# A change to a kernel

A Trainium2 kernel in raw Bass. Each change is traced through the code before it is run; then its result is given, and at the end why.

## The inputs

From the reference program:

~~~python
kernel_name = 'mk_conv_seq_d1_conv_nchw256_r2_398f8d'
_drawn_inputs = setup_inputs
def setup_inputs(seed: int=0):
    np.random.seed(seed)
    _w = jnp.asarray
    def _rec_inputs():
        import jax
        import jax.numpy as jnp
        _gk = jax.random.key(seed)
        x = -0.0002928 + 1 * jax.random.normal(jax.random.fold_in(_gk, 1), (4, 128, 32, 32), jnp.float32)
        return x
    x = _rec_inputs()
    def _L0_conv_setup():
        import jax, jax.numpy as jnp
        import numpy as np
        EPS = 1e-05
        N_GROUPS = 4
        key = jax.random.key(seed)
        ks = jax.random.split(key, 4)
        B, C, H, W = (4, 128, 32, 32)
        x = jax.random.normal(ks[0], (B, C, H, W), dtype=jnp.float32)
        gn_gamma = jnp.ones((C,), dtype=jnp.float32)
        gn_beta = jnp.zeros((C,), dtype=jnp.float32)
        w_qkv = jax.random.normal(ks[1], (3 * C, C), dtype=jnp.float32) / np.sqrt(C)
        b_qkv = jnp.zeros((3 * C,), dtype=jnp.float32)
        w_out = jax.random.normal(ks[2], (C, C), dtype=jnp.float32) / np.sqrt(C)
        b_out = jnp.zeros((C,), dtype=jnp.float32)
        return {'x': x, 'gn_gamma': gn_gamma, 'gn_beta': gn_beta, 'w_qkv': w_qkv, 'b_qkv': b_qkv, 'w_out': w_out, 'b_out': b_out}
    _L0_conv_all = _L0_conv_setup()
    _L0_conv_in = {k: v for k, v in _L0_conv_all.items() if k in ('gn_gamma', 'gn_beta', 'w_qkv', 'b_qkv', 'w_out', 'b_out')}
    del _L0_conv_all
    return {'x': x, 'L0_conv_gn_gamma': _L0_conv_in['gn_gamma'], 'L0_conv_gn_beta': _L0_conv_in['gn_beta'], 'L0_conv_w_qkv': _L0_conv_in['w_qkv'], 'L0_conv_b_qkv': _L0_conv_in['b_qkv'], 'L0_conv_w_out': _L0_conv_in['w_out'], 'L0_conv_b_out': _L0_conv_in['b_out']}
def setup_inputs(seed=0):
    import zlib
    import numpy as np
    out = dict(_drawn_inputs(seed))
    spreads = {'L0_conv_gn_gamma': (1.0, 0.2),
     'L0_conv_gn_beta': (0.0, 0.1),
     'L0_conv_b_qkv': (0.0, 0.1),
     'L0_conv_b_out': (0.0, 0.1)}
    factors = {}
    for name, (base, spread) in spreads.items():
        noise = np.random.default_rng([zlib.crc32(name.encode()), seed]).standard_normal(out[name].shape)
        drawn = base * np.exp(spread * noise) if base else spread * noise
        out[name] = jnp.asarray(drawn.astype(out[name].dtype))
    for name, factor in factors.items():
        out[name] = (out[name] * factor).astype(out[name].dtype)
    return out
~~~

## The kernel

This version passes the check below. Parts that the changes do not touch are left out, as marked.

~~~python
import concourse.bass as bass
from concourse import mybir
from contextlib import ExitStack
def attention_kernel(nc, x, vectors, weights, out):
    fp32 = mybir.dt.float32
    fp32r = mybir.dt.float32r
    ALU = mybir.AluOpType
    ACT = mybir.ActivationFunctionType
    AX = mybir.AxisListType
    BATCHES, C, H, W = x.shape
    N = H * W
    GROUPS = 4
    CG = C // GROUPS
    EPS = 1e-5
    SCALE = float(C) ** -0.5
    HALF = 512
    HALVES = N // HALF
    BLOCKS = N // 128
    QB = HALF // 128
    KT = N // 128
    RING = 4
    FIRST = 128
    SPLIT = 640
    JOBS = 5
    Z0, V0, V1, Z1, V2 = range(JOBS)
    JOB_SLOT = {4: Z0, 5: V0, 6: V1, 7: Z1}
    V_TILES = {V0: (0, 3), V1: (3, 6), V2: (6, 8)}
    V_NO = {V0: 0, V1: 1, V2: 2}
    VW = C + 2
# ... lines 30 to 32 left out
    with ctx:
        def sb(name, shape, dt=fp32):
            return ctx.enter_context(nc.sbuf_tensor(name, shape, dt))
        def ps(name, shape):
            return ctx.enter_context(nc.psum_tensor(name, shape, fp32))
        def sem(name):
            return ctx.enter_context(nc.semaphore(name))
        xs = sb("xs", [C, BATCHES, N])
        vecs = sb("vecs", [C, 6])
        GAMMA, BETA, BQ, BK, BV, BOUT = (vecs[:, i:i + 1] for i in range(6))
        ws = sb("ws", [128, 4, C])
        WQ_T, WK_T, WV, WOUT_T = (ws[:, i, :] for i in range(4))
        blank = sb("blank", [128, 256], fp32r)
        ident = sb("ident", [128, 128])
        ones = sb("ones", [128, 128])
        group_mean = sb("group_mean", [128, 128])
        minus_mean = sb("minus_mean", [128, 128])
        minus_half = sb("minus_half", [128, BATCHES])
        centring = sb("centring", [128, 128])
        wqk = sb("wqk", [128, 2, C])
        fold_hi, fold_lo = sb("fold_hi", [C, C], fp32r), sb("fold_lo", [C, C], fp32r)
        wv_out = sb("wv_out", [C, VW])
        bias_product = sb("bias_product", [C, 1])
        z_bias = sb("z_bias", [C, 1])
# ... lines 57 to 66 left out
        y_hi, y_lo = sb("y_hi", [C, 2, N], fp32r), sb("y_lo", [C, 2, N], fp32r)
        z_hi, z_lo = sb("z_hi", [C, 2, N], fp32r), sb("z_lo", [C, 2, N], fp32r)
# ... lines 69 to 78 left out
        scores = ps("scores", [128, 2, N])
        turned = ps("turned", [128, 2, HALF])
        mixed = ps("mixed", [C, HALF])
        projected = ps("projected", [128, HALF])
        DEV, MINUS_MEAN, VARIANCE = 0, 8, 16
        setup = scores[:, 1, :]
        SET_W, SET_V, SET_OUT, SET_U, SET_S, SET_G, SET_Z = 0, 256, 384, 385, 386, 512, 640
        s_x = [[sem(f"x_loaded_{b}_{h}") for h in range(HALVES if b < 2 else 1)] for b in range(BATCHES)]
        s_w = sem("weights_loaded")
        s_vecs = sem("vectors_loaded")
        s_blank = sem("blank_made")
        s_const = sem("constants_made")
        s_step = sem("dve_step")
# ... lines 92 to 97 left out
        s_norm = sem("norm_ready")
# ... lines 99 to 101 left out
        s_folded = sem("folds_done")
        s_fold_hi = sem("fold_head_ready")
        s_fold_lo = sem("fold_tail_ready")
        s_setup = sem("setup_vectors_ready")
# ... lines 106 to 110 left out
        s_z0 = sem("first_z_pieces_projected")
        s_z0_hi = sem("first_z_head_pieces_ready")
        s_z0_lo = sem("first_z_tail_pieces_ready")
        s_v0 = sem("first_v_projected")
        s_v0_hi = sem("first_v_head_ready")
        s_v0_lo = sem("first_v_tail_ready")
# ... lines 117 to 136 left out
        def after(b, i, k):
            return (b, i + k) if i + k < BLOCKS else (b + 1, i + k - BLOCKS)
        def job_count(b, job):
            return JOBS * (b - 1) + job + 1
        def pt_count(b, i, j):
            return 2 * (BLOCKS * b + i) + j + 1
        @block_ctx.sync
        def _(sp):
            sp.dma_start(xs[:, 0, 0:HALF], x_v[0, :, 0:HALF]).then_inc(s_x[0][0], 16)
            sp.dma_start(ws[:, :, :], weights.rearrange("p (t c) -> p t c", t=4)).then_inc(s_w, 16)
            for h in range(HALVES):
                half = slice(h * HALF, (h + 1) * HALF)
                sp.dma_start(xs[:, 1, half], x_v[1, :, half]).then_inc(s_x[1][h], 16)
            for b in range(2, BATCHES):
                sp.dma_start(xs[:, b, :], x_v[b]).then_inc(s_x[b][0], 16)
            for b in range(BATCHES):
                for g in range(HALVES):
                    sp.wait_ge(s_result, HALVES * b + g + 1)
                    sp.dma_start(out_v[b, :, g * HALF:(g + 1) * HALF], result[:, g, :]).then_inc(s_stored[g], 16)
            for g in range(HALVES):
                sp.wait_ge(s_stored[g], 16 * BATCHES)
        @block_ctx.gpsimd
        def _(pool):
            pool.memset(ident[:, :], 0.0).then_inc(s_const, 1)
            pool.memset(group_mean[:, :], 0.0).then_inc(s_const, 1)
            pool.memset(minus_half[:, :], -0.5).then_inc(s_const, 1)
# ... lines 163 to 169 left out
            pool.wait_ge(s_const, 5 + GROUPS)
            pool.tensor_tensor(centring[:, :], ident[:, :], group_mean[:, :], ALU.subtract).then_inc(s_const, 1)
            pool.tensor_scalar(minus_mean[:, :], group_mean[:, :], -1.0, None, ALU.mult).then_inc(s_const, 1)
            def rstd_of(lo, hi, n):
                pool.wait_ge(s_var_eps, n)
                pool.tensor_tensor(rstd[:, lo:hi], var_eps[:, lo:hi], minus_half[:, lo:hi],
                                   ALU.pow).then_inc(s_rstd, 1)
            def y_tail(b, h):
                half = slice(h * HALF, (h + 1) * HALF)
                pool.wait_ge(s_y, b)
                pool.wait_ge(s_y_hi, b)
                pool.tensor_tensor(y_lo[:, b % 2, half], y[:, b % 2, half], y_hi[:, b % 2, half].bitcast(fp32),
                                   ALU.subtract).then_inc(s_y_lo, 1)
            def normalise(b, i):
                pool.wait_ge(s_inv, BLOCKS * b + i + 1)
                pool.tensor_scalar(probs[:, i % RING, :], probs[:, i % RING, :], inv_sum[:, i:i + 1], 1.0,
                                   ALU.mult, ALU.mult).then_inc(s_probs, 1)
            pool.wait_ge(s_vecs, 16)
            pool.tensor_tensor(bias_product[:, :], BQ, BK, ALU.mult).then_inc(s_bias_product, 1)
            rstd_of(0, 1, 1)
            rest = slice(SPLIT, N)
            pool.wait_ge(s_norm, 1)
            pool.tensor_scalar(y[:, 0, rest], xs[:, 0, rest], norm_a[:, 0:1], norm_b[:, 0:1],
                               ALU.mult, ALU.add).then_inc(s_y0_rest, 1)
            pool.wait_ge(s_y0_rest, 1)
            pool.wait_ge(s_y0_hi, 3)
            pool.tensor_tensor(y_lo[:, 0, rest], y[:, 0, rest], y_hi[:, 0, rest].bitcast(fp32),
                               ALU.subtract).then_inc(s_y0_lo_rest, 1)
            normalise(0, 0)
            normalise(0, 1)
            for b in range(BATCHES):
                for i in range(BLOCKS):
                    behind = 0 < b < BATCHES - 1 and i == 3
                    if behind:
                        y_tail(b + 1, 0)
                    if after(b, i, 2)[0] < BATCHES:
                        normalise(*after(b, i, 2))
                    if behind:
                        y_tail(b + 1, 1)
                    if b == 0 and i == 1:
                        rstd_of(1, 2, 2)
                    if b == 1 and i == 1:
                        rstd_of(2, BATCHES, 3)
                    if b == 0 and i == 2:
                        pool.wait_ge(s_norm, 2)
                        pool.tensor_scalar(y[:, 1, :], xs[:, 1, :], norm_a[:, 1:2], norm_b[:, 1:2],
                                           ALU.mult, ALU.add).then_inc(s_y, 1)
                    if b == 0 and i == 3:
                        y_tail(1, 0)
                        y_tail(1, 1)
        @block_ctx.scalar
        def _(act):
            act.dma_start(xs[:, 0, HALF:N], x_v[0, :, HALF:N]).then_inc(s_x[0][1], 16)
            act.dma_start(vecs[:, :], vectors).then_inc(s_vecs, 16)
            def y_head(b):
                act.wait_ge(s_y, b)
                act.activation(y_hi[:, b % 2, :], y[:, b % 2, :], ACT.Copy).then_inc(s_y_hi, 1)
            def projection_head(b, job):
                act.wait_ge(s_pj, job_count(b, job))
                if job in V_TILES:
                    lo, hi = V_TILES[job]
                    act.activation(v_hi[:, b % 2, lo:hi, :],
                                   projected[:, 0:(hi - lo) * VW].rearrange("p (t c) -> p t c", c=VW)[:, :, 0:C],
                                   ACT.Copy).then_inc(s_pj_hi, 1)
                else:
                    half = slice(0, HALF) if job == Z0 else slice(HALF, N)
                    act.activation(z_hi[:, b % 2, half], projected[:, :], ACT.Identity,
                                   bias=z_bias[:, :]).then_inc(s_pj_hi, 1)
            def exponentials(b, i):
                act.wait_ge(s_shift, BLOCKS * b + i + 1)
                if BLOCKS * b + i >= RING:
                    act.wait_ge(s_turned, 2 * (BLOCKS * b + i - RING + 1))
                act.activation(probs[:, i % RING, :], scores[:, i % 2, :], ACT.Exp,
                               bias=shift[:, i:i + 1], accum_out=row_sum[:, i:i + 1]).then_inc(s_exp, 1)
            def turned_heads(b, i):
                g = i // QB
                if i % QB == 0 and HALVES * b + g >= 2:
                    act.wait_ge(s_mixed, QB * (HALVES * b + g - 1))
                for j in range(2):
                    act.wait_ge(s_turned, pt_count(b, i, j))
                    act.activation(pt_hi[:, g, j * 4:(j + 1) * 4, i % QB * 128:(i % QB + 1) * 128],
                                   turned[:, j, :].rearrange("p (k n) -> p k n", n=128),
                                   ACT.Copy).then_inc(s_pt_hi, 1)
            act.wait_ge(s_w_turned, 1)
            act.activation(wqk[:, :, :], setup[:, SET_W:SET_W + 2 * C].rearrange("p (t c) -> p t c", c=C),
                           ACT.Copy).then_inc(s_wqk, 1)
            act.wait_ge(s_folded, 1)
            act.activation(fold_hi[:, :], setup[:, SET_G:SET_G + C], ACT.Copy, scale=SCALE).then_inc(s_fold_hi, 1)
            act.wait_ge(s_norm, 1)
            for piece in (slice(0, FIRST), slice(FIRST, SPLIT)):
                act.activation(y_hi[:, 0, piece], xs[:, 0, piece], ACT.Identity, scale=norm_a[:, 0:1],
                               bias=norm_b[:, 0:1]).then_inc(s_y0_hi, 1)
            act.wait_ge(s_folded, 1)
            act.activation(z_bias[:, :], setup[:, SET_Z:SET_Z + 1], ACT.Copy, scale=SCALE).then_inc(s_setup, 1)
            act.wait_ge(s_z0, 1)
            act.wait_ge(s_setup, 1)
            act.activation(z_hi[:, 0, 0:FIRST], projected[:, 0:FIRST], ACT.Identity,
                           bias=z_bias[:, :]).then_inc(s_z0_hi, 1)
            act.activation(y_hi[:, 0, SPLIT:N], xs[:, 0, SPLIT:N], ACT.Identity, scale=norm_a[:, 0:1],
                           bias=norm_b[:, 0:1]).then_inc(s_y0_hi, 1)
            act.wait_ge(s_z0, 2)
            act.activation(z_hi[:, 0, FIRST:HALF], turned[:, 0, FIRST:HALF], ACT.Identity,
                           bias=z_bias[:, :]).then_inc(s_z0_hi, 1)
            def first_value_heads(job, bank):
                lo, hi = V_TILES[job]
                act.wait_ge(s_v0, V_NO[job] + 1)
                act.activation(v_hi[:, 0, lo:hi, :],
                               bank[:, 0:(hi - lo) * VW].rearrange("p (t c) -> p t c", c=VW)[:, :, 0:C],
                               ACT.Copy).then_inc(s_v0_hi, 1)
            act.wait_ge(s_folded, 2)
            act.activation(wv_out[:, 0:C], setup[:, SET_V:SET_V + C], ACT.Copy).then_inc(s_setup, 1)
            act.activation(wv_out[:, C:C + 1], setup[:, SET_U:SET_U + 1], ACT.Copy, scale=SCALE).then_inc(s_setup, 1)
            act.activation(bias_score[:, :], setup[:, SET_S:SET_S + 1], ACT.Copy, scale=SCALE).then_inc(s_setup, 1)
            act.activation(out_bias[:, :], setup[:, SET_OUT:SET_OUT + 1], ACT.Identity, bias=BOUT).then_inc(s_setup, 1)
            first_value_heads(V0, turned[:, 1, :])
            exponentials(0, 0)
            act.wait_ge(s_z0, 3)
            act.activation(z_hi[:, 0, HALF:N], mixed[:, :], ACT.Identity, bias=z_bias[:, :]).then_inc(s_z0_hi, 1)
            exponentials(0, 1)
            first_value_heads(V1, projected)
            for b in range(BATCHES):
                last = b + 1 == BATCHES
                for i in range(BLOCKS):
                    turned_heads(b, i)
                    if i == 0 and b > 0:
                        projection_head(b, V2)
                    if i == 0 and b == 0:
                        first_value_heads(V2, projected)
                    if i in JOB_SLOT and not last:
                        projection_head(b + 1, JOB_SLOT[i])
                    if after(b, i, 2)[0] < BATCHES:
                        exponentials(*after(b, i, 2))
                    if i == 2 and not last:
                        y_head(b + 1)
        @block_ctx.vector
        def _(dve):
            steps_done = [0]
            def step(ins):
                steps_done[0] += 1
                ins.then_inc(s_step, 1)
            def half_stats(b, h):
                dve.wait_ge(s_x[b][h if b < 2 else 0], 16)
                step(dve.bn_stats(stats[:, b * HALVES + h, :], xs[:, b, h * HALF:(h + 1) * HALF]))
            def channel_stats(lo, hi):
                dve.wait_ge(s_step, steps_done[0])
                for b in range(lo, hi):
                    dve.bn_aggr(mean_var[:, b, :], stats[:, b * HALVES:(b + 1) * HALVES, :]
                                .rearrange("p a k -> p (a k)")).then_inc(s_means, 1)
            def channel_spreads(lo, hi, matmuls, sums):
                dve.wait_ge(s_gmean, matmuls)
                dve.wait_ge(s_means, hi)
                for b in range(lo, hi):
                    deviation = sums[:, DEV + b:DEV + b + 1]
                    dve.scalar_tensor_tensor(out=spread[:, b:b + 1], in0=deviation, scalar=deviation,
                                             in1=mean_var[:, b, 1:2], op0=ALU.mult, op1=ALU.add).then_inc(s_spread, 1)
            def variances(lo, hi, n, sums):
                dve.wait_ge(s_gvar, n)
                dve.tensor_scalar(var_eps[:, lo:hi], sums[:, VARIANCE + lo:VARIANCE + hi], EPS, None,
                                  ALU.add).then_inc(s_var_eps, 1)
            def coefficients(lo, hi, n, minus_means):
                dve.wait_ge(s_rstd, n)
                dve.wait_ge(s_gmean, 2 * n)
                step(dve.tensor_scalar(norm_a[:, lo:hi], rstd[:, lo:hi], GAMMA, None, ALU.mult))
                dve.wait_ge(s_step, steps_done[0])
                for b in range(lo, hi):
                    dve.scalar_tensor_tensor(out=norm_b[:, b:b + 1],
                                             in0=minus_means[:, MINUS_MEAN + b:MINUS_MEAN + b + 1],
                                             scalar=norm_a[:, b:b + 1], in1=BETA, op0=ALU.mult,
                                             op1=ALU.add).then_inc(s_norm, 1)
            def normalised(b):
                dve.wait_ge(s_norm, b + 1)
                if b >= 2:
                    dve.wait_ge(s_pj, job_count(b - 1, Z0))
                dve.tensor_scalar(y[:, b % 2, :], xs[:, b, :], norm_a[:, b:b + 1], norm_b[:, b:b + 1],
                                  ALU.mult, ALU.add).then_inc(s_y, 1)
            def value_tiles(job, bank):
                lo, hi = V_TILES[job]
                return bank[:, 0:(hi - lo) * VW].rearrange("p (t c) -> p t c", c=VW)
            def key_biases(b, job, bank):
                lo, hi = V_TILES[job]
                dve.tensor_scalar(key_bias[:, b % 2, lo:hi], value_tiles(job, bank)[:, :, C], bias_score[:, :], None,
                                  ALU.add).then_inc(s_key_bias, 1)
            def value_tails(b, job, bank, s_lo):
                lo, hi = V_TILES[job]
                dve.tensor_tensor(v_lo[:, b % 2, lo:hi, :], value_tiles(job, bank)[:, :, 0:C],
                                  v_hi[:, b % 2, lo:hi, :].bitcast(fp32), ALU.subtract).then_inc(s_lo, 1)
            def projection_tail(b, job):
                dve.wait_ge(s_pj_hi, job_count(b, job))
                if job in V_TILES:
                    key_biases(b, job, projected)
                    value_tails(b, job, projected, s_pj_lo)
                else:
                    half = slice(0, HALF) if job == Z0 else slice(HALF, N)
                    dve.scalar_tensor_tensor(out=z_lo[:, b % 2, half], in0=projected[:, :], scalar=z_bias[:, :],
                                             in1=z_hi[:, b % 2, half].bitcast(fp32), op0=ALU.add,
                                             op1=ALU.subtract).then_inc(s_pj_lo, 1)
            def first_z_tail(n, bank, lo, hi):
                dve.wait_ge(s_z0_hi, n)
                dve.scalar_tensor_tensor(out=z_lo[:, 0, lo:hi], in0=bank, scalar=z_bias[:, :],
                                         in1=z_hi[:, 0, lo:hi].bitcast(fp32), op0=ALU.add,
                                         op1=ALU.subtract).then_inc(s_z0_lo, 1)
            def maximum(b, i):
                n = BLOCKS * b + i
                dve.wait_ge(s_scores, n + 1)
                dve.tensor_reduce(neg_max[:, i:i + 1], scores[:, i % 2, :], AX.X, ALU.max,
                                  negate=True).then_inc(s_max, 1)
                bias = key_bias[:, b % 2, i:i + 1]
                if n == 0:
                    dve.wait_ge(s_setup, 5)
                    first_key_biases(V0, turned[:, 1, :])
                dve.wait_ge(s_key_bias, 3 * b + min(i // 3, 2) + 1)
                dve.wait_ge(s_max, n + 1)
                dve.tensor_scalar(shift[:, i:i + 1], neg_max[:, i:i + 1], bias, bias, ALU.subtract,
                                  ALU.add).then_inc(s_shift, 1)
            def inverse_sum(b, i):
                dve.wait_ge(s_exp, BLOCKS * b + i + 1)
                dve.reciprocal(inv_sum[:, i:i + 1], row_sum[:, i:i + 1]).then_inc(s_inv, 1)
            def turned_tails(b, i):
                g = i // QB
                for j in range(2):
                    dve.wait_ge(s_pt_hi, pt_count(b, i, j))
                    to = (slice(None), g, slice(j * 4, (j + 1) * 4), slice(i % QB * 128, (i % QB + 1) * 128))
                    dve.tensor_tensor(pt_lo[to], turned[:, j, :].rearrange("p (k n) -> p k n", n=128),
                                      pt_hi[to].bitcast(fp32), ALU.subtract).then_inc(s_pt_lo, 1)
            def results(b, g, bank):
                dve.wait_ge(s_mixed, QB * (HALVES * b + g + 1))
                if b >= 1:
                    dve.wait_ge(s_stored[g], 16 * b)
                dve.scalar_tensor_tensor(out=result[:, g, :], in0=bank[:, :], scalar=out_bias[:, :],
                                         in1=xs[:, b, g * HALF:(g + 1) * HALF], op0=ALU.add,
                                         op1=ALU.add).then_inc(s_result, 1)
            dve.memset(blank[:, :].bitcast(fp32), 0.0).then_inc(s_blank, 1)
            half_stats(0, 0)
            half_stats(0, 1)
            channel_stats(0, 1)
            channel_spreads(0, 1, 1, projected)
            variances(0, 1, 1, projected)
            dve.wait_ge(s_fold_hi, 1)
            dve.scalar_tensor_tensor(out=fold_lo[:, :], in0=setup[:, SET_G:SET_G + C], scalar=SCALE,
                                     in1=fold_hi[:, :].bitcast(fp32), op0=ALU.mult,
                                     op1=ALU.subtract).then_inc(s_fold_lo, 1)
            dve.wait_ge(s_vecs, 16)
            coefficients(0, 1, 1, mixed)
            dve.wait_ge(s_norm, 1)
            pieces = (slice(0, FIRST), slice(FIRST, SPLIT))
            dve.tensor_scalar(y[:, 0, pieces[0]], xs[:, 0, pieces[0]], norm_a[:, 0:1], norm_b[:, 0:1],
                              ALU.mult, ALU.add).then_inc(s_y0, 1)
            dve.wait_ge(s_y0, 1)
            dve.wait_ge(s_y0_hi, 1)
            dve.tensor_tensor(y_lo[:, 0, pieces[0]], y[:, 0, pieces[0]], y_hi[:, 0, pieces[0]].bitcast(fp32),
                              ALU.subtract).then_inc(s_y0_lo, 1)
            dve.tensor_scalar(y[:, 0, pieces[1]], xs[:, 0, pieces[1]], norm_a[:, 0:1], norm_b[:, 0:1],
                              ALU.mult, ALU.add).then_inc(s_y0, 1)
            dve.wait_ge(s_y0, 2)
            dve.wait_ge(s_y0_hi, 2)
            dve.tensor_tensor(y_lo[:, 0, pieces[1]], y[:, 0, pieces[1]], y_hi[:, 0, pieces[1]].bitcast(fp32),
                              ALU.subtract).then_inc(s_y0_lo, 1)
            dve.wait_ge(s_setup, 1)
            first_z_tail(1, projected[:, 0:FIRST], 0, FIRST)
            half_stats(1, 0)
            first_z_tail(2, turned[:, 0, FIRST:HALF], FIRST, HALF)
            def first_value_tails(job, bank):
                dve.wait_ge(s_v0_hi, V_NO[job] + 1)
                value_tails(0, job, bank, s_v0_lo)
            def first_key_biases(job, bank):
                dve.wait_ge(s_v0_hi, V_NO[job] + 1)
                key_biases(0, job, bank)
            maximum(0, 0)
            maximum(0, 1)
            inverse_sum(0, 0)
            first_value_tails(V0, turned[:, 1, :])
            half_stats(1, 1)
            inverse_sum(0, 1)
            first_z_tail(3, mixed[:, :], HALF, N)
            first_key_biases(V1, projected)
            first_value_tails(V1, projected)
            channel_stats(1, 2)
            for b in range(BATCHES):
                last = b + 1 == BATCHES
                for i in range(BLOCKS):
                    ahead = after(b, i, 2)
                    if ahead[0] < BATCHES:
                        maximum(*ahead)
                    turned_tails(b, i)
                    if i == 0 and b > 0:
                        projection_tail(b, V2)
                    if b == 0 and i == 0:
                        first_key_biases(V2, projected)
                        first_value_tails(V2, projected)
                        channel_spreads(1, 2, 4, mixed)
                    if b == 0 and i == 1:
                        variances(1, 2, 2, mixed)
                    if b == 1 and i == 1:
                        channel_spreads(2, BATCHES, 6, projected)
                    if i in JOB_SLOT and not last:
                        projection_tail(b + 1, JOB_SLOT[i])
                    if i == 7:
                        results(b, 0, mixed)
                    if i == 3 and b > 0:
                        results(b - 1, 1, mixed)
                    if ahead[0] < BATCHES:
                        inverse_sum(*ahead)
                    if b == 0 and i == 2:
                        coefficients(1, 2, 2, mixed)
                    if b == 0 and i >= QB:
                        half_stats(2 + (i - QB) // 2, i % 2)
                        if i == 7:
                            channel_stats(2, BATCHES)
                    if b == 1 and i == 1:
                        variances(2, BATCHES, 3, projected)
# ... lines 480 to 484 left out
        def _(pe):
            def group_means(lo, hi, sums, minus_means):
                pe.wait_ge(s_means, hi)
                pe.matmul(sums[:, DEV + lo:DEV + hi], centring[:, :], mean_var[:, lo:hi, 0],
                          start=True, stop=True).then_inc(s_gmean, 1)
                pe.matmul(minus_means[:, MINUS_MEAN + lo:MINUS_MEAN + hi], minus_mean[:, :],
                          mean_var[:, lo:hi, 0], start=True, stop=True).then_inc(s_gmean, 1)
            def group_variances(lo, hi, sums):
                pe.wait_ge(s_spread, hi)
                pe.matmul(sums[:, VARIANCE + lo:VARIANCE + hi], group_mean[:, :], spread[:, lo:hi],
                          start=True, stop=True).then_inc(s_gvar, 1)
            def values(b, job, bank):
                lo, hi = V_TILES[job]
                for t in range(lo, hi):
                    mm = pe.matmul(bank[:, (t - lo) * VW:(t - lo) * VW + C + 1], y[:, b % 2, t * 128:(t + 1) * 128],
                                   wv_out[:, 0:C + 1], start=True, stop=True)
                return mm
            def projection(b, job):
                if b == 2 and job == Z0:
                    pe.wait_ge(s_norm, BATCHES)
                if job_count(b, job) > 1:
                    pe.wait_ge(s_pj_lo, job_count(b, job) - 1)
                if job in V_TILES:
                    pe.wait_ge(s_y, b)
                    if b == 1 and job == V0:
                        pe.wait_ge(s_v0_lo, 3)
                    mm = values(b, job, projected)
                else:
                    half = slice(0, HALF) if job == Z0 else slice(HALF, N)
                    pe.wait_ge(s_y_lo, HALVES * (b - 1) + (1 if job == Z0 else 2))
                    pe.wait_ge(s_y_hi, b)
                    if b == 1:
                        pe.wait_ge(s_v0_lo, 3)
                    pe.matmul(projected[:, :], fold_hi[:, :], y_hi[:, b % 2, half], start=True, stop=False)
                    pe.matmul(projected[:, :], fold_hi[:, :], y_lo[:, b % 2, half], start=False, stop=False)
                    mm = pe.matmul(projected[:, :], fold_lo[:, :], y_hi[:, b % 2, half], start=False, stop=True)
                mm.then_inc(s_pj, 1)
            halves = [slice(h * HALF, (h + 1) * HALF) for h in range(HALVES)]
            def block_scores(b, i):
                n = BLOCKS * b + i
                if b > 0 and i == 0:
                    pe.wait_ge(s_pj_lo, job_count(b, Z0))
                    pe.wait_ge(s_y_lo, HALVES * b)
                if b > 0 and i == QB:
                    pe.wait_ge(s_pj_lo, job_count(b, Z1))
                if b == 0 and i == QB:
                    pe.wait_ge(s_z0_lo, 3)
                if n >= 2:
                    pe.wait_ge(s_exp, n - 1)
                query = slice(i * 128, (i + 1) * 128)
                to = [scores[:, i % 2, half] for half in halves]
                for h in range(HALVES):
                    pe.matmul(to[h], z_hi[:, b % 2, query], y_hi[:, b % 2, halves[h]], start=True, stop=False)
                    pe.matmul(to[h], z_hi[:, b % 2, query], y_lo[:, b % 2, halves[h]], start=False, stop=False)
                for h in range(HALVES):
                    mm = pe.matmul(to[h], z_lo[:, b % 2, query], y_hi[:, b % 2, halves[h]], start=False, stop=True)
                mm.then_inc(s_scores, 1)
            def turn(b, i):
                pe.wait_ge(s_probs, BLOCKS * b + i + 1)
                for j in range(2):
                    if BLOCKS * b + i > 0:
                        pe.wait_ge(s_pt_lo, pt_count(b, i, j) - 2)
                    for k in range(4):
                        key = (j * 4 + k) * 128
                        mm = pe.transpose(turned[:, j, k * 128:(k + 1) * 128],
                                          probs[:, i % RING, key:key + 128], ident[:, :])
                    mm.then_inc(s_turned, 1)
            def mix(b, g, chunk, bank):
                group = HALVES * b + g
                if chunk == 0 and bank is mixed:
                    if group > 0:
                        pe.wait_ge(s_result, group)
                    else:
                        pe.wait_ge(s_norm, 2)
                        pe.wait_ge(s_z0_lo, 3)
                if chunk % 2 == 0:
                    pe.wait_ge(s_pt_lo, pt_count(b, QB * g + QB - 1, chunk // 2))
                if chunk == 0 and g == 0:
                    if b > 0:
                        pe.wait_ge(s_pj_lo, job_count(b, V2))
                    else:
                        pe.wait_ge(s_v0_lo, 3)
                for k in range(2 * chunk, 2 * chunk + 2):
                    v = (slice(None), b % 2, k, slice(None))
                    pe.matmul(bank[:, :], v_hi[v], pt_hi[:, g, k, :], start=(k == 0), stop=False)
                    pe.matmul(bank[:, :], v_hi[v], pt_lo[:, g, k, :], start=False, stop=False)
                    mm = pe.matmul(bank[:, :], v_lo[v], pt_hi[:, g, k, :], start=False, stop=(k == KT - 1))
                mm.then_inc(s_mixed, 1)
            def keep_warm(count):
                for _ in range(count):
                    pe.matmul(scores[:, 0, 0:128], ident[:, :], ident[:, :], start=True, stop=True)
            pe.wait_ge(s_blank, 1)
            for k in range(16):
                rows = slice(k % 4 * 32, k % 4 * 32 + 32)
                pe.matmul(scores[:, k % 4 // 2, k % 2 * HALF:k % 2 * HALF + 128], blank[rows, 0:128],
                          blank[rows, 0:128], start=True, stop=True)
            for k in range(10):
                pe.matmul(scores[:, 0, 0:256], blank[:, 0:128], blank[:, :], start=True, stop=True)
            pe.wait_ge(s_const, 7 + GROUPS)
            keep_warm(3)
            pe.wait_ge(s_w, 16)
            pe.transpose(setup[:, SET_W:SET_W + C], WQ_T, ident[:, :])
            pe.transpose(setup[:, SET_W + C:SET_W + 2 * C], WK_T, ident[:, :]).then_inc(s_w_turned, 1)
            group_means(0, 1, projected, mixed)
            group_variances(0, 1, projected)
            pe.wait_ge(s_wqk, 1)
            pe.matmul(setup[:, SET_G:SET_G + C], wqk[:, 0, :], wqk[:, 1, :], start=True, stop=True)
            pe.wait_ge(s_vecs, 16)
            pe.matmul(setup[:, SET_Z:SET_Z + 1], wqk[:, 1, :], BQ, start=True, stop=True).then_inc(s_folded, 1)
            pe.matmul(setup[:, SET_U:SET_U + 1], wqk[:, 0, :], BK, start=True, stop=True)
            pe.matmul(setup[:, SET_V:SET_V + C], WV, WOUT_T, start=True, stop=True)
            pe.matmul(setup[:, SET_OUT:SET_OUT + 1], WOUT_T, BV, start=True, stop=True)
            pe.wait_ge(s_bias_product, 1)
            pe.matmul(setup[:, SET_S:SET_S + 1], ones[:, :], bias_product[:, :], start=True, stop=True).then_inc(s_folded, 1)
            keep_warm(2)
            first = slice(0, FIRST)
            left = slice(FIRST, HALF)
            pe.wait_ge(s_norm, 1)
            pe.wait_ge(s_fold_hi, 1)
            pe.wait_ge(s_fold_lo, 1)
            pe.wait_ge(s_y0_hi, 1)
            pe.matmul(projected[:, first], fold_hi[:, :], y_hi[:, 0, first], start=True, stop=False)
            pe.matmul(projected[:, first], fold_lo[:, :], y_hi[:, 0, first], start=False, stop=False)
            pe.wait_ge(s_y0_lo, 1)
            pe.matmul(projected[:, first], fold_hi[:, :], y_lo[:, 0, first], start=False, stop=True).then_inc(s_z0, 1)
            pe.wait_ge(s_y0_hi, 2)
            pe.matmul(turned[:, 0, left], fold_hi[:, :], y_hi[:, 0, left], start=True, stop=False)
            pe.matmul(turned[:, 0, left], fold_lo[:, :], y_hi[:, 0, left], start=False, stop=False)
            to = [scores[:, 0, half] for half in halves]
            pe.wait_ge(s_z0_hi, 1)
            pe.matmul(to[0], z_hi[:, 0, first], y_hi[:, 0, halves[0]], start=True, stop=False)
            pe.wait_ge(s_y0_lo, 2)
            pe.matmul(turned[:, 0, left], fold_hi[:, :], y_lo[:, 0, left], start=False, stop=True).then_inc(s_z0, 1)
            pe.matmul(to[0], z_hi[:, 0, first], y_lo[:, 0, halves[0]], start=False, stop=False)
            pe.wait_ge(s_y0_hi, 3)
            pe.matmul(to[1], z_hi[:, 0, first], y_hi[:, 0, halves[1]], start=True, stop=False)
            pe.wait_ge(s_z0_lo, 1)
            pe.matmul(to[0], z_lo[:, 0, first], y_hi[:, 0, halves[0]], start=False, stop=True)
            pe.matmul(to[1], z_lo[:, 0, first], y_hi[:, 0, halves[1]], start=False, stop=False)
            pe.wait_ge(s_y0_lo_rest, 1)
            pe.matmul(to[1], z_hi[:, 0, first], y_lo[:, 0, halves[1]], start=False, stop=True).then_inc(s_scores, 1)
            pe.wait_ge(s_setup, 5)
            values(0, V0, turned[:, 1, :]).then_inc(s_v0, 1)
            pe.wait_ge(s_z0_lo, 2)
            block_scores(0, 1)
            pe.matmul(mixed[:, :], fold_hi[:, :], y_hi[:, 0, halves[1]], start=True, stop=False)
            pe.matmul(mixed[:, :], fold_hi[:, :], y_lo[:, 0, halves[1]], start=False, stop=False)
            pe.matmul(mixed[:, :], fold_lo[:, :], y_hi[:, 0, halves[1]], start=False, stop=True).then_inc(s_z0, 1)
            pe.wait_ge(s_y0_rest, 1)
            values(0, V1, projected).then_inc(s_v0, 1)
            for b in range(BATCHES):
                last = b + 1 == BATCHES
                for i in range(BLOCKS):
                    ahead = after(b, i, 2)
                    if ahead[0] < BATCHES:
                        block_scores(*ahead)
                    if b == 0 and i == 0:
                        pe.wait_ge(s_v0_lo, 1)
                    turn(b, i)
                    if b == 0 and i == 0:
                        pe.wait_ge(s_v0_lo, 2)
                        values(0, V2, projected).then_inc(s_v0, 1)
                    if b == 0 and i == 0:
                        pe.wait_ge(s_z0_lo, 3)
                        group_means(1, 2, mixed, mixed)
                    if b == 0 and i == 1:
                        group_variances(1, 2, mixed)
                    if i == 0 and b > 0:
                        projection(b, V2)
                    if i in JOB_SLOT and not last:
                        projection(b + 1, JOB_SLOT[i])
                    if i >= QB:
                        mix(b, 0, i - QB, mixed)
                    elif b > 0:
                        mix(b - 1, 1, i, mixed)
                    if b == 1 and i == 0:
                        pe.wait_ge(s_pj_lo, job_count(1, V2))
                        group_means(2, BATCHES, projected, projected)
                    if b == 1 and i == 1:
# ... lines 664 to 666 left out
_N = 'L0_conv_'
def kernel(**inputs):
# ... lines 669 to 682 left out
    for name, a in (("x", x), ("vectors", vectors), ("weights", weights)):
        arrays[f"in_{name}_dram"] = a
        args.append(nc.dram_tensor(f"in_{name}_dram", a.shape, _mybir.dt.from_np(a.dtype), kind="ExternalInput").ap())
    args.append(nc.dram_tensor("out_0_dram", x.shape, _mybir.dt.float32, kind="ExternalOutput").ap())
# ... lines 687 to 690 left out
~~~

## The check

Each version is built for the chip and then run in the instruction-level simulator with its race detector on. The run must end, and the outputs must be finite and agree with the reference within bounds. A version can fail by a data race, a semaphore race, a deadlock, NaN or inf, wrong values, a read of memory that it has not written, or a refusal by the build. The simulator fills memory that was never written with NaN and refuses most reads of bytes that still belong to an earlier tile.

## Change 1, to the kernel above

~~~diff
--- before.py
+++ after.py
@@ -42,7 +42,7 @@
         GAMMA, BETA, BQ, BK, BV, BOUT = (vecs[:, i:i + 1] for i in range(6))
         ws = sb("ws", [128, 4, C])
         WQ_T, WK_T, WV, WOUT_T = (ws[:, i, :] for i in range(4))
-        blank = sb("blank", [128, 256], fp32r)
+        blank = sb("blank", [128, 128])
         ident = sb("ident", [128, 128])
         ones = sb("ones", [128, 128])
         group_mean = sb("group_mean", [128, 128])
@@ -196,6 +196,7 @@
             pool.tensor_tensor(y_lo[:, 0, rest], y[:, 0, rest], y_hi[:, 0, rest].bitcast(fp32),
                                ALU.subtract).then_inc(s_y0_lo_rest, 1)
             normalise(0, 0)
+            rstd_of(1, 2, 2)
             normalise(0, 1)
             for b in range(BATCHES):
                 for i in range(BLOCKS):
@@ -206,17 +207,14 @@
                         normalise(*after(b, i, 2))
                     if behind:
                         y_tail(b + 1, 1)
-                    if b == 0 and i == 1:
-                        rstd_of(1, 2, 2)
                     if b == 1 and i == 1:
                         rstd_of(2, BATCHES, 3)
-                    if b == 0 and i == 2:
+                    if b == 0 and i == 0:
                         pool.wait_ge(s_norm, 2)
                         pool.tensor_scalar(y[:, 1, :], xs[:, 1, :], norm_a[:, 1:2], norm_b[:, 1:2],
                                            ALU.mult, ALU.add).then_inc(s_y, 1)
-                    if b == 0 and i == 3:
-                        y_tail(1, 0)
-                        y_tail(1, 1)
+                    if b == 0 and i in (2, 3):
+                        y_tail(1, i - 2)
         @block_ctx.scalar
         def _(act):
             act.dma_start(xs[:, 0, HALF:N], x_v[0, :, HALF:N]).then_inc(s_x[0][1], 16)
@@ -284,17 +282,17 @@
             first_value_heads(V0, turned[:, 1, :])
             exponentials(0, 0)
             act.wait_ge(s_z0, 3)
-            act.activation(z_hi[:, 0, HALF:N], mixed[:, :], ACT.Identity, bias=z_bias[:, :]).then_inc(s_z0_hi, 1)
+            act.activation(z_hi[:, 0, HALF:N], projected[:, :], ACT.Identity,
+                           bias=z_bias[:, :]).then_inc(s_z0_hi, 1)
             exponentials(0, 1)
-            first_value_heads(V1, projected)
             for b in range(BATCHES):
                 last = b + 1 == BATCHES
                 for i in range(BLOCKS):
                     turned_heads(b, i)
                     if i == 0 and b > 0:
                         projection_head(b, V2)
-                    if i == 0 and b == 0:
-                        first_value_heads(V2, projected)
+                    if b == 0 and i in (0, 1):
+                        first_value_heads((V1, V2)[i], (mixed, projected)[i])
                     if i in JOB_SLOT and not last:
                         projection_head(b + 1, JOB_SLOT[i])
                     if after(b, i, 2)[0] < BATCHES:
@@ -398,22 +396,23 @@
                 dve.scalar_tensor_tensor(out=result[:, g, :], in0=bank[:, :], scalar=out_bias[:, :],
                                          in1=xs[:, b, g * HALF:(g + 1) * HALF], op0=ALU.add,
                                          op1=ALU.add).then_inc(s_result, 1)
-            dve.memset(blank[:, :].bitcast(fp32), 0.0).then_inc(s_blank, 1)
+            dve.memset(blank[:, :], 0.0).then_inc(s_blank, 1)
             half_stats(0, 0)
             half_stats(0, 1)
             channel_stats(0, 1)
             channel_spreads(0, 1, 1, projected)
             variances(0, 1, 1, projected)
-            dve.wait_ge(s_fold_hi, 1)
-            dve.scalar_tensor_tensor(out=fold_lo[:, :], in0=setup[:, SET_G:SET_G + C], scalar=SCALE,
-                                     in1=fold_hi[:, :].bitcast(fp32), op0=ALU.mult,
-                                     op1=ALU.subtract).then_inc(s_fold_lo, 1)
+            half_stats(1, 0)
             dve.wait_ge(s_vecs, 16)
             coefficients(0, 1, 1, mixed)
             dve.wait_ge(s_norm, 1)
             pieces = (slice(0, FIRST), slice(FIRST, SPLIT))
             dve.tensor_scalar(y[:, 0, pieces[0]], xs[:, 0, pieces[0]], norm_a[:, 0:1], norm_b[:, 0:1],
                               ALU.mult, ALU.add).then_inc(s_y0, 1)
+            dve.wait_ge(s_fold_hi, 1)
+            dve.scalar_tensor_tensor(out=fold_lo[:, :], in0=setup[:, SET_G:SET_G + C], scalar=SCALE,
+                                     in1=fold_hi[:, :].bitcast(fp32), op0=ALU.mult,
+                                     op1=ALU.subtract).then_inc(s_fold_lo, 1)
             dve.wait_ge(s_y0, 1)
             dve.wait_ge(s_y0_hi, 1)
             dve.tensor_tensor(y_lo[:, 0, pieces[0]], y[:, 0, pieces[0]], y_hi[:, 0, pieces[0]].bitcast(fp32),
@@ -426,7 +425,8 @@
                               ALU.subtract).then_inc(s_y0_lo, 1)
             dve.wait_ge(s_setup, 1)
             first_z_tail(1, projected[:, 0:FIRST], 0, FIRST)
-            half_stats(1, 0)
+            half_stats(1, 1)
+            channel_stats(1, 2)
             first_z_tail(2, turned[:, 0, FIRST:HALF], FIRST, HALF)
             def first_value_tails(job, bank):
                 dve.wait_ge(s_v0_hi, V_NO[job] + 1)
@@ -435,15 +435,14 @@
                 dve.wait_ge(s_v0_hi, V_NO[job] + 1)
                 key_biases(0, job, bank)
             maximum(0, 0)
+            channel_spreads(1, 2, 4, mixed)
             maximum(0, 1)
             inverse_sum(0, 0)
+            variances(1, 2, 2, mixed)
             first_value_tails(V0, turned[:, 1, :])
-            half_stats(1, 1)
             inverse_sum(0, 1)
-            first_z_tail(3, mixed[:, :], HALF, N)
-            first_key_biases(V1, projected)
-            first_value_tails(V1, projected)
-            channel_stats(1, 2)
+            first_z_tail(3, projected[:, :], HALF, N)
+            coefficients(1, 2, 2, mixed)
             for b in range(BATCHES):
                 last = b + 1 == BATCHES
                 for i in range(BLOCKS):
@@ -453,12 +452,9 @@
                     turned_tails(b, i)
                     if i == 0 and b > 0:
                         projection_tail(b, V2)
-                    if b == 0 and i == 0:
-                        first_key_biases(V2, projected)
-                        first_value_tails(V2, projected)
-                        channel_spreads(1, 2, 4, mixed)
-                    if b == 0 and i == 1:
-                        variances(1, 2, 2, mixed)
+                    if b == 0 and i in (0, 1):
+                        first_key_biases((V1, V2)[i], (mixed, projected)[i])
+                        first_value_tails((V1, V2)[i], (mixed, projected)[i])
                     if b == 1 and i == 1:
                         channel_spreads(2, BATCHES, 6, projected)
                     if i in JOB_SLOT and not last:
@@ -469,8 +465,6 @@
                         results(b - 1, 1, mixed)
                     if ahead[0] < BATCHES:
                         inverse_sum(*ahead)
-                    if b == 0 and i == 2:
-                        coefficients(1, 2, 2, mixed)
                     if b == 0 and i >= QB:
                         half_stats(2 + (i - QB) // 2, i % 2)
                         if i == 7:
@@ -555,8 +549,7 @@
                     if group > 0:
                         pe.wait_ge(s_result, group)
                     else:
-                        pe.wait_ge(s_norm, 2)
-                        pe.wait_ge(s_z0_lo, 3)
+                        pe.wait_ge(s_v0_lo, 3)
                 if chunk % 2 == 0:
                     pe.wait_ge(s_pt_lo, pt_count(b, QB * g + QB - 1, chunk // 2))
                 if chunk == 0 and g == 0:
@@ -572,20 +565,15 @@
                 mm.then_inc(s_mixed, 1)
             def keep_warm(count):
                 for _ in range(count):
-                    pe.matmul(scores[:, 0, 0:128], ident[:, :], ident[:, :], start=True, stop=True)
+                    pe.matmul(scores[:, 0, 0:128], blank[:, :], blank[:, :], start=True, stop=True)
             pe.wait_ge(s_blank, 1)
-            for k in range(16):
-                rows = slice(k % 4 * 32, k % 4 * 32 + 32)
-                pe.matmul(scores[:, k % 4 // 2, k % 2 * HALF:k % 2 * HALF + 128], blank[rows, 0:128],
-                          blank[rows, 0:128], start=True, stop=True)
-            for k in range(10):
-                pe.matmul(scores[:, 0, 0:256], blank[:, 0:128], blank[:, :], start=True, stop=True)
+            keep_warm(10)
             pe.wait_ge(s_const, 7 + GROUPS)
-            keep_warm(3)
             pe.wait_ge(s_w, 16)
             pe.transpose(setup[:, SET_W:SET_W + C], WQ_T, ident[:, :])
             pe.transpose(setup[:, SET_W + C:SET_W + 2 * C], WK_T, ident[:, :]).then_inc(s_w_turned, 1)
             group_means(0, 1, projected, mixed)
+            keep_warm(1)
             group_variances(0, 1, projected)
             pe.wait_ge(s_wqk, 1)
             pe.matmul(setup[:, SET_G:SET_G + C], wqk[:, 0, :], wqk[:, 1, :], start=True, stop=True)
@@ -596,7 +584,7 @@
             pe.matmul(setup[:, SET_OUT:SET_OUT + 1], WOUT_T, BV, start=True, stop=True)
             pe.wait_ge(s_bias_product, 1)
             pe.matmul(setup[:, SET_S:SET_S + 1], ones[:, :], bias_product[:, :], start=True, stop=True).then_inc(s_folded, 1)
-            keep_warm(2)
+            keep_warm(3)
             first = slice(0, FIRST)
             left = slice(FIRST, HALF)
             pe.wait_ge(s_norm, 1)
@@ -623,15 +611,16 @@
             pe.matmul(to[1], z_lo[:, 0, first], y_hi[:, 0, halves[1]], start=False, stop=False)
             pe.wait_ge(s_y0_lo_rest, 1)
             pe.matmul(to[1], z_hi[:, 0, first], y_lo[:, 0, halves[1]], start=False, stop=True).then_inc(s_scores, 1)
+            group_means(1, 2, mixed, mixed)
             pe.wait_ge(s_setup, 5)
             values(0, V0, turned[:, 1, :]).then_inc(s_v0, 1)
             pe.wait_ge(s_z0_lo, 2)
             block_scores(0, 1)
-            pe.matmul(mixed[:, :], fold_hi[:, :], y_hi[:, 0, halves[1]], start=True, stop=False)
-            pe.matmul(mixed[:, :], fold_hi[:, :], y_lo[:, 0, halves[1]], start=False, stop=False)
-            pe.matmul(mixed[:, :], fold_lo[:, :], y_hi[:, 0, halves[1]], start=False, stop=True).then_inc(s_z0, 1)
+            group_variances(1, 2, mixed)
+            pe.matmul(projected[:, :], fold_hi[:, :], y_hi[:, 0, halves[1]], start=True, stop=False)
+            pe.matmul(projected[:, :], fold_hi[:, :], y_lo[:, 0, halves[1]], start=False, stop=False)
+            pe.matmul(projected[:, :], fold_lo[:, :], y_hi[:, 0, halves[1]], start=False, stop=True).then_inc(s_z0, 1)
             pe.wait_ge(s_y0_rest, 1)
-            values(0, V1, projected).then_inc(s_v0, 1)
             for b in range(BATCHES):
                 last = b + 1 == BATCHES
                 for i in range(BLOCKS):
@@ -642,13 +631,11 @@
                         pe.wait_ge(s_v0_lo, 1)
                     turn(b, i)
                     if b == 0 and i == 0:
-                        pe.wait_ge(s_v0_lo, 2)
+                        pe.wait_ge(s_norm, 2)
+                        values(0, V1, mixed).then_inc(s_v0, 1)
+                    if b == 0 and i == 1:
+                        pe.wait_ge(s_z0_lo, 3)
                         values(0, V2, projected).then_inc(s_v0, 1)
-                    if b == 0 and i == 0:
-                        pe.wait_ge(s_z0_lo, 3)
-                        group_means(1, 2, mixed, mixed)
-                    if b == 0 and i == 1:
-                        group_variances(1, 2, mixed)
                     if i == 0 and b > 0:
                         projection(b, V2)
                     if i in JOB_SLOT and not last:
~~~

### Trace

1. Hunks in order.
 - `blank` becomes fp32 [128,128].
 - Pool: `rstd_of(1, 2, 2)` goes between `normalise(0, 0)` and `normalise(0, 1)`. The batch 1 `y` moves to i=0. `y_tail(1, 0)` and `y_tail(1, 1)` move to i=2 and i=3.
 - ACT: the third z piece is read from `projected`. V1 heads come from `mixed` at i=0 and V2 heads from `projected` at i=1.
 - DVE: plain `blank` memset. `half_stats(1, 0)` moves before `coefficients(0,…)`, and `fold_lo` moves after `s_norm` and y piece 0. `half_stats(1, 1)` and `channel_stats(1, 2)` come earlier. Spreads, variances and coefficients of batch 1 move before the loop. V1/V2 tails are at i=0/1.
 - PE: `mix` waits `s_v0_lo` 3. Warm matmuls change. `group_means(1, 2, mixed, mixed)` and `group_variances(1, 2, mixed)` move before the loop. Z1 goes to `projected`, V1 to `mixed` at i=0, V2 to `projected` at i=1.

2. `blank`. `keep_warm` reads `blank[:, :]` in fp32, after `pe.wait_ge(s_blank, 1)` behind the memset. The output is 128 columns of `scores[:, 0]`, one bank. No printed line reads that bank until `maximum(0, 0)`, and the first real group there opens with `start=True`. The transposes still follow `pe.wait_ge(s_const, 7 + GROUPS)`, so `ident` is ready. The memory shrinks.

3. `s_step`. `half_stats(0,*)` give 2 and `channel_stats(0, 1)` waits 2. `half_stats(1, 0)` gives 3, `coefficients(0)` gives 4 and waits 4. `half_stats(1, 1)` gives 5, and `channel_stats(1, 2)` waits 5. Both halves are loaded, since each stats call waits its own `s_x[1][h]`, issued by SP with no wait in front. Counts are consistent.

4. Batch 1 statistics through PE. `group_means(1, 2, …)` waits `s_means` 2. Does the DVE reach it? Before `channel_stats(1, 2)` it needs `s_setup` 1 and `s_z0_hi` 1, both from ACT after `s_z0` 1, which PE issued long before. The writes go to `mixed` columns 1 and 9. The previous reader, `coefficients(0)` on column 8, finished before `s_norm` 1, which PE already waited for. `s_gmean` reaches 4.

5. DVE then runs `maximum(0, 0)`: `s_scores` 1, `s_setup` 5, and `s_v0_hi` 1 from ACT behind PE's V0. PE issues V0 after group means without needing spreads, so it goes on. `channel_spreads(1, 2, 4, mixed)` waits for both means matmuls, so column 1 is not read while PE writes column 9 of that bank. `maximum(0, 1)` needs `s_scores` 2 from `block_scores(0, 1)`, issued before PE's `s_spread` 2 wait. `group_variances` writes column 17 after the spread read is complete. `variances` waits `s_gvar` 2.

6. Pool and the rstd chain. Pool: `normalise(0, 0)` needs `s_inv` 1, then `s_var_eps` 2. The DVE issues `inverse_sum(0, 0)` before `variances`, and ACT's `exponentials(0, 0)` precedes its `s_z0` 3 wait. So `s_rstd` 2 arrives. `inverse_sum(0, 1)` needs `s_exp` 2: ACT waits `s_z0` 3, PE's Z1 matmuls after `group_variances`, already satisfiable. `coefficients(1, 2, 2, mixed)` then brings `s_norm` to 2. No cycle appears.

7. Z1 in `projected`. The earlier contents are the first z piece, read by ACT (`s_z0_hi` 1) and DVE (`s_z0_lo` 1). PE has waited for both, and for `s_z0_lo` 2. The DVE tail 3 waits `s_z0_hi` 3, so ACT and DVE reads of the bank are ordered. V2 at i=1 follows `pe.wait_ge(s_z0_lo, 3)`.

8. V1 in `mixed`. PE waits `s_norm` 2, after spread, variance and the column 9 read. The write covers columns 0–388 of 512 with `start=True` on each tile. Operands: `y` tiles 3–5 span 384–767, covered by earlier `s_y0_lo` 2 and `s_y0_rest` 1. ACT waits `s_v0` 2, DVE `s_v0_hi` 2. `mix` at i=4 waits `s_v0_lo` 3; the DVE is FIFO, so V1 key biases and tails are done. The lost `s_norm` 2 wait is carried by the wait at i=0, and the lost `s_z0_lo` 3 wait concerned a Z1 that is no longer in `mixed`.

9. Key biases by trip. i=0: `maximum(0, 2)` needs `s_key_bias` 1, then V1 makes it 2. i=1: `maximum(0, 3)` needs 2, then V2 makes 3. i=4: `maximum(0, 6)` needs 3. On ACT at i=0: heads, V1, `exponentials(0, 2)`; DVE asks `s_exp` 3 only after V1 tails. At i=1 the same with V2. Both hold. Job order at i=4: `projection(1, Z0)` waits `s_v0_lo` 3, already reached at i=1. From i=7 and in b=1 the banks are used as before.

10. Pool loop. i=0: `normalise(0, 2)` then `s_norm` 2 and `y[:, 1]`, a slot with no earlier use. i=2: `normalise(0, 4)` then `y_tail(1, 0)` waiting `s_y_hi` 1, from ACT's i=2 after `exponentials(0, 4)`, which needs `s_turned` 2. i=3: the second tail. PE wants `s_y_lo` 1 at i=4. Closed. The call that runs `normalised(b)` is in the left-out DVE lines; the function itself waits `s_norm` 3 or more, so its `s_y` comes after Pool's.

11. `fold_lo` moved. PE still waits `s_fold_lo` 1. Its input is `scores[:, 1, 512:640]`. ACT's `z_bias` reads `scores[:, 1, 640]`, the same bank. Earlier `fold_lo` came before `s_norm` 1, and ACT waits `s_norm` before `z_bias`. Now `fold_lo` follows `s_norm`, and `z_bias` waits only `s_folded` 1. Nothing orders the two reads. The Trainium skill's PSUM page says ScalarE and VectorE reads of one bank × quadrant at the same time collide.

12. How close are they? After `s_norm` 1 ACT first runs two activations with pointer scale and bias: at 186 + 2·93 + 0.833·N ns they take about 480 and 800 ns, less some overlap, so `z_bias` starts about 1.2 µs later. The DVE runs a 128-column `tensor_scalar` and then a 128-column `fold_lo`, each a few hundred ns, and `s_fold_hi` predates ACT's `s_norm` wait. The reads miss each other by about half a microsecond. Neither changes data, so a detector of unordered conflicting accesses has only a read pair here; one that demands order for every pair on a bank would object.

13. The next writer of that bank is `block_scores(0, 1)`, after `s_fold_lo`, `s_setup` 5 and `s_z0_lo` 2, so both reads are over.

14. Weighing: no deadlock, stale value or uninitialised read was found. The riskiest new write is V1 into `mixed`, closed by `pe.wait_ge(s_norm, 2)`. The remaining doubt is the unordered read pair of step 11, separated in time. A pass is forecast, with a bank-conflict report as the alternative.

Verdict before the run: it passes the check (chance of passing: 77 in 100).

### Result

The version failed with a data race.

~~~text
PsumBankConflict: PSUM bank conflict (core 0): Activation READ(scores) and the earlier DVE READ(scores) both use PSUM bank 3, partitions 0-31, and nothing orders them: the earlier instruction is DVE instruction #11 and engine Activation is only synchronized with DVE instructions through #9.
Prior Instruction I-513 : DVE TensorScalarPtr wait:S[fold_head_ready]>=1 out=[dt.float32r@fold_lo_set:[[128, 128], [1, 128]]] in=[dt.float32@scores_set+1536:[[2048, 128], [1, 128]], 0.08838834764831845, dt.float32@fold_hi_set:[[128, 128], [1, 128]]] op0=AluOpType.mult reverse0=False op1=AluOpType.subtract reverse1=False apply_transpose=False is_tensor_scalar_addr=False is_scalar_tensor_tensor=True is_tensor_tensor_scan=False negate_second_output=False  update:S[fold_tail_ready]++1
Current Instruction I-206 : ACT Activation wait:S[folds_done]>=1 out=[dt.float32@z_bias_set:[[1, 128], [1, 1]]] in=[dt.float32@scores_set+1664:[[2048, 128], [1, 1]], 0, 0.08838834764831845, 0] func=ActivationFunctionType.Copy  update:S[setup_vectors_ready]++1
~~~

## Trying a fix

Step 11 found it: DVE #11 is the moved `fold_lo`; Activation's I-206, `z_bias`, knows DVE only through #9, the `norm_b` write, and both read PSUM bank 3. A `s_fold_lo` wait before `z_bias` orders them and keeps the move.

~~~diff
--- before.py
+++ after.py
@@ -259,4 +259,5 @@
                                bias=norm_b[:, 0:1]).then_inc(s_y0_hi, 1)
             act.wait_ge(s_folded, 1)
+            act.wait_ge(s_fold_lo, 1)
             act.activation(z_bias[:, :], setup[:, SET_Z:SET_Z + 1], ACT.Copy, scale=SCALE).then_inc(s_setup, 1)
             act.wait_ge(s_z0, 1)
~~~

The count 1 comes only when the DVE read of bank 3 has completed. No cycle arises: `fold_lo` needs `s_fold_hi`, raised earlier by ACT, and `s_norm`, while the DVE waits for `s_y0_hi` and `s_setup` only afterwards. Later uses of `mixed`, `projected` and `turned` are each ordered by `s_norm`, `s_z0_lo` or `s_v0_lo`. The risk left is a second unordered pair that this report hid; a pass is likely. Chance of passing: 89 in 100.

The patched version passed the check.

The run confirms that the added wait closes the reported pair and leaves nothing else that this check refuses; the patched version was not run on a chip. It cures the fault and keeps the move. It gives up only the freedom of `z_bias` to read beside `fold_lo`. Moving `z_bias` behind `act.wait_ge(s_z0, 1)` would also order the pair, since PE waits for `s_fold_lo` 1 first. The forecast's "each ordered by" three semaphores fails in the loop: `mix` later waits `s_result` and `turn` waits `s_pt_lo`. The matmul that raises `s_gvar` to 3, for which `variances(2, BATCHES, 3, projected)` waits, is among the left-out lines, so not every later use of `projected` can be read here.

## Why change 1 failed

The Trainium skill's PSUM page decides the case: accesses of two engines to one bank and quadrant must be kept apart, reads against reads included. Before the change `fold_lo` stood ahead of `coefficients(0, 1, 1, mixed)`, so `act.wait_ge(s_norm, 1)` covered it in DVE order.

On a chip, overlapping reads raise `PSUM_COLLISION` and return wrong data. Step 12's timing estimate puts the reads apart, but nothing enforces it; not run.

The trace in hindsight. Step 11 found the exact pair and the lost order. Step 12 went wrong: "Neither changes data, so a detector of unordered conflicting accesses has only a read pair here". It took a read pair as harmless and estimated time as a substitute for order, though the PSUM page, cited one step earlier, counts reads against reads and says that colliding readers mostly get wrong data. Step 14 therefore ranked a certain missing edge below a pass.

Step 4 is wrong that `s_setup` 1 comes from ACT after `s_z0` 1: the `z_bias` activation that raises it stands before `act.wait_ge(s_z0, 1)`, and only `s_z0_hi` 1 follows that wait. The absence of a deadlock there is not affected, and the patched version keeps that position.

The claim in step 12 that the miss is half a microsecond rests on no DVE timing worked out there.

To carry over. When an instruction that reads or writes PSUM is moved past a semaphore increment, list the other engines' accesses to the same bank and quadrant that relied on that increment for their order, reads included, and require that some chain of semaphore waits, new or already in place, orders each pair; a time gap is not enough.
